# Layer-0 rotary scratch buffers, latent/rotary stage order, and the time of the second key operand's clearing and tail loads

A Trainium2 kernel in raw Bass, reviewed for correctness before it was run.

## The reference

~~~python
import numpy as np
import jax
import jax.numpy as jnp
def _softmax(x, axis=-1):
    return jax.nn.softmax(x, axis=axis)
def _gelu(x):
    return jax.nn.gelu(x, approximate=True)
def _silu(x):
    return jax.nn.silu(x)
def _sigmoid(x):
    return jax.nn.sigmoid(x)
def _layernorm(x, axis=-1, eps=1e-05):
    m = jnp.mean(x, axis=axis, keepdims=True)
    v = jnp.var(x, axis=axis, keepdims=True)
    return (x - m) / jnp.sqrt(v + eps)
def _scatter_add(tgt, idx, src, axis=0):
    return tgt.at[idx].add(src)
def _segment_sum(src, seg, n):
    return jax.ops.segment_sum(src, seg, n)
kernel_name = 'mk_adaln_d2_jaxref_r8_ef5b47'
def setup_inputs(seed: int=0):
    np.random.seed(seed)
    _w = jnp.asarray
    def _L0_attn_setup():
        import jax, jax.numpy as jnp
        import numpy as np
        D_MODEL = 128
        N_HEADS = 16
        HEAD_DIM = D_MODEL // N_HEADS
        KV_LATENT = 32
        LN_EPS = 1e-05
        def apply_rope(x):
            b, h, t, d = x.shape
            half = d // 2
            pos = jnp.arange(t, dtype=x.dtype)[:, None]
            inv_freq = 1.0 / 10000.0 ** (jnp.arange(half, dtype=x.dtype) / half)
            angles = pos * inv_freq[None, :]
            sin = jnp.sin(angles)[None, None]
            cos = jnp.cos(angles)[None, None]
            x1, x2 = (x[..., :half], x[..., half:])
            return jnp.concatenate([x1 * cos - x2 * sin, x1 * sin + x2 * cos], axis=-1)
        key = jax.random.key(seed)
        ks = jax.random.split(key, 6)
        d, L = (D_MODEL, KV_LATENT)
        s = 1.0 / np.sqrt(d)
        sl = 1.0 / np.sqrt(L)
        return {'x': jax.random.normal(ks[0], (2, 256, d), dtype=jnp.float32), 'W_q': jax.random.uniform(ks[1], (d, d), jnp.float32, -s, s), 'W_dkv': jax.random.uniform(ks[2], (d, L), jnp.float32, -s, s), 'W_uk': jax.random.uniform(ks[3], (L, d), jnp.float32, -sl, sl), 'W_uv': jax.random.uniform(ks[4], (L, d), jnp.float32, -sl, sl), 'W_o': jax.random.uniform(ks[5], (d, d), jnp.float32, -s, s), 'ln_gamma': jnp.ones((L,), jnp.float32), 'ln_beta': jnp.zeros((L,), jnp.float32)}
    _L0_attn_in = _L0_attn_setup()
    def _L0_ffn_setup():
        import jax, jax.numpy as jnp
        import numpy as np
        HIDDEN = 128
        NUM_EXPERTS = 8
        TOP_K = 2
        B, S = (4, 128)
        key = jax.random.key(seed)
        ks = jax.random.split(key, 8)
        H, E = (HIDDEN, NUM_EXPERTS)
        sc = lambda fan_in: 1.0 / np.sqrt(fan_in)
        x = jax.random.normal(ks[0], (B, S, H), dtype=jnp.float32)
        Wr = jax.random.uniform(ks[1], (H, E), minval=-sc(H), maxval=sc(H), dtype=jnp.float32)
        br = jax.random.uniform(ks[2], (E,), minval=-sc(H), maxval=sc(H), dtype=jnp.float32)
        W1 = jax.random.uniform(ks[3], (E, H, 2 * H), minval=-sc(H), maxval=sc(H), dtype=jnp.float32)
        b1 = jax.random.uniform(ks[4], (E, 2 * H), minval=-sc(H), maxval=sc(H), dtype=jnp.float32)
        W2 = jax.random.uniform(ks[5], (E, 2 * H, H), minval=-sc(2 * H), maxval=sc(2 * H), dtype=jnp.float32)
        b2 = jax.random.uniform(ks[6], (E, H), minval=-sc(2 * H), maxval=sc(2 * H), dtype=jnp.float32)
        return {'x': x, 'Wr': Wr, 'br': br, 'W1': W1, 'b1': b1, 'W2': W2, 'b2': b2}
    _L0_ffn_in = _L0_ffn_setup()
    _L0_c = _w((lambda *s: np.random.randn(*s).astype(np.float32) * 0.05)(4, 128))
    _L0_wmod = _w((lambda *s: np.random.randn(*s).astype(np.float32) * 0.05)(128, 6 * 128) * 128 ** (-0.5))
    def _L1_attn_setup():
        import jax, jax.numpy as jnp
        import numpy as np
        B, T, C, H = (2, 256, 128, 16)
        R = 32
        LORA_SCALE = 0.5
        HD = C // H
        def lora_linear(x, w, b, la, lb):
            return x @ w.T + b + LORA_SCALE * (x @ la.T @ lb.T)
        key = jax.random.key(seed)
        ks = jax.random.split(key, 8)
        std = 0.02
        return {'x': jax.random.normal(ks[0], (B, T, C), jnp.float32), 'w_attn': jax.random.normal(ks[1], (3 * C, C), jnp.float32) * std, 'b_attn': jnp.zeros((3 * C,), jnp.float32), 'la_attn': jax.random.normal(ks[2], (R, C), jnp.float32) * std, 'lb_attn': jax.random.normal(ks[3], (3 * C, R), jnp.float32) * std, 'w_proj': jax.random.normal(ks[4], (C, C), jnp.float32) * std, 'b_proj': jnp.zeros((C,), jnp.float32), 'la_proj': jax.random.normal(ks[5], (R, C), jnp.float32) * std, 'lb_proj': jax.random.normal(ks[6], (C, R), jnp.float32) * std}
    _L1_attn_in = _L1_attn_setup()
    def _L1_ffn_setup():
        import jax, jax.numpy as jnp
        import numpy as np
        K = 2
        CAP_FACTOR = 1.25
        key = jax.random.key(seed)
        ks = jax.random.split(key, 6)
        B, T, C, H, E = (8, 256, 128, 512, 8)
        return {'x': jax.random.normal(ks[0], (B, T, C), dtype=jnp.float32), 'Wr': jax.random.normal(ks[1], (C, E), dtype=jnp.float32) * 0.02, 'W1': jax.random.normal(ks[2], (E, C, H), dtype=jnp.float32) * 0.02, 'b1': jax.random.normal(ks[3], (E, H), dtype=jnp.float32) * 0.02, 'W2': jax.random.normal(ks[4], (E, H, C), dtype=jnp.float32) * 0.02, 'b2': jax.random.normal(ks[5], (E, C), dtype=jnp.float32) * 0.02}
    _L1_ffn_in = _L1_ffn_setup()
    _L1_c = _w((lambda *s: np.random.randn(*s).astype(np.float32) * 0.05)(4, 128))
    _L1_wmod = _w((lambda *s: np.random.randn(*s).astype(np.float32) * 0.05)(128, 6 * 128) * 128 ** (-0.5))
    _d = {'L0_attn_x': _L0_attn_in['x'], 'L0_attn_W_q': _L0_attn_in['W_q'], 'L0_attn_W_dkv': _L0_attn_in['W_dkv'], 'L0_attn_W_uk': _L0_attn_in['W_uk'], 'L0_attn_W_uv': _L0_attn_in['W_uv'], 'L0_attn_W_o': _L0_attn_in['W_o'], 'L0_attn_ln_gamma': _L0_attn_in['ln_gamma'], 'L0_attn_ln_beta': _L0_attn_in['ln_beta'], 'L0_ffn_Wr': _L0_ffn_in['Wr'], 'L0_ffn_br': _L0_ffn_in['br'], 'L0_ffn_W1': _L0_ffn_in['W1'], 'L0_ffn_b1': _L0_ffn_in['b1'], 'L0_ffn_W2': _L0_ffn_in['W2'], 'L0_ffn_b2': _L0_ffn_in['b2'], 'L0_c': _L0_c, 'L0_wmod': _L0_wmod, 'L1_attn_w_attn': _L1_attn_in['w_attn'], 'L1_attn_b_attn': _L1_attn_in['b_attn'], 'L1_attn_la_attn': _L1_attn_in['la_attn'], 'L1_attn_lb_attn': _L1_attn_in['lb_attn'], 'L1_attn_w_proj': _L1_attn_in['w_proj'], 'L1_attn_b_proj': _L1_attn_in['b_proj'], 'L1_attn_la_proj': _L1_attn_in['la_proj'], 'L1_attn_lb_proj': _L1_attn_in['lb_proj'], 'L1_ffn_Wr': _L1_ffn_in['Wr'], 'L1_ffn_W1': _L1_ffn_in['W1'], 'L1_ffn_b1': _L1_ffn_in['b1'], 'L1_ffn_W2': _L1_ffn_in['W2'], 'L1_ffn_b2': _L1_ffn_in['b2'], 'L1_c': _L1_c, 'L1_wmod': _L1_wmod}
    _x0 = _d['L0_attn_x']
    _d['L0_attn_x'] = jax.random.normal(jax.random.fold_in(jax.random.key(seed), 1), (4, 512, 128), dtype=_x0.dtype)
    del _x0
    return _d
def reference(L0_attn_x, L0_attn_W_q, L0_attn_W_dkv, L0_attn_W_uk, L0_attn_W_uv, L0_attn_W_o, L0_attn_ln_gamma, L0_attn_ln_beta, L0_ffn_Wr, L0_ffn_br, L0_ffn_W1, L0_ffn_b1, L0_ffn_W2, L0_ffn_b2, L0_c, L0_wmod, L1_attn_w_attn, L1_attn_b_attn, L1_attn_la_attn, L1_attn_lb_attn, L1_attn_w_proj, L1_attn_b_proj, L1_attn_la_proj, L1_attn_lb_proj, L1_ffn_Wr, L1_ffn_W1, L1_ffn_b1, L1_ffn_W2, L1_ffn_b2, L1_c, L1_wmod):
    def _L0_attn_ref(x, W_q, W_dkv, W_uk, W_uv, W_o, ln_gamma, ln_beta):
        import jax, jax.numpy as jnp
        import numpy as np
        D_MODEL = 128
        N_HEADS = 16
        HEAD_DIM = D_MODEL // N_HEADS
        KV_LATENT = 32
        LN_EPS = 1e-05
        def apply_rope(x):
            b, h, t, d = x.shape
            half = d // 2
            pos = jnp.arange(t, dtype=x.dtype)[:, None]
            inv_freq = 1.0 / 10000.0 ** (jnp.arange(half, dtype=x.dtype) / half)
            angles = pos * inv_freq[None, :]
            sin = jnp.sin(angles)[None, None]
            cos = jnp.cos(angles)[None, None]
            x1, x2 = (x[..., :half], x[..., half:])
            return jnp.concatenate([x1 * cos - x2 * sin, x1 * sin + x2 * cos], axis=-1)
        b, t, _ = x.shape
        q = (x @ W_q).reshape(b, t, N_HEADS, HEAD_DIM).transpose(0, 2, 1, 3)
        lat = x @ W_dkv
        mu = jnp.mean(lat, axis=-1, keepdims=True)
        var = jnp.mean(jnp.square(lat - mu), axis=-1, keepdims=True)
        lat = (lat - mu) * jax.lax.rsqrt(var + LN_EPS) * ln_gamma + ln_beta
        k = (lat @ W_uk).reshape(b, t, N_HEADS, HEAD_DIM).transpose(0, 2, 1, 3)
        v = (lat @ W_uv).reshape(b, t, N_HEADS, HEAD_DIM).transpose(0, 2, 1, 3)
        q = apply_rope(q)
        k = apply_rope(k)
        scores = jnp.einsum('bhqd,bhkd->bhqk', q, k) / jnp.sqrt(jnp.float32(HEAD_DIM))
        causal = jnp.tril(jnp.ones((t, t), dtype=bool))
        scores = jnp.where(causal[None, None], scores, -jnp.inf)
        attn = jax.nn.softmax(scores, axis=-1)
        out = jnp.einsum('bhqk,bhkd->bhqd', attn, v)
        out = out.transpose(0, 2, 1, 3).reshape(b, t, D_MODEL)
        return out @ W_o
    def _L0_ffn_ref(x, Wr, br, W1, b1, W2, b2):
        import jax, jax.numpy as jnp
        import numpy as np
        HIDDEN = 128
        NUM_EXPERTS = 8
        TOP_K = 2
        B, S = (4, 128)
        B_, S_, H = x.shape
        xf = x.reshape(-1, H)
        logits = xf @ Wr + br
        topk_w, topk_idx = jax.lax.top_k(logits, TOP_K)
        topk_w = jax.nn.softmax(topk_w, axis=-1)
        gate = jnp.sum(jax.nn.one_hot(topk_idx, NUM_EXPERTS, dtype=xf.dtype) * topk_w[..., None], axis=1)
        h = jax.nn.relu(jnp.einsum('th,ehf->etf', xf, W1) + b1[:, None, :])
        y = jnp.einsum('etf,efh->eth', h, W2) + b2[:, None, :]
        out = jnp.einsum('te,eth->th', gate, y)
        return out.reshape(B_, S_, H)
    def _L1_attn_ref(x, w_attn, b_attn, la_attn, lb_attn, w_proj, b_proj, la_proj, lb_proj):
        import jax, jax.numpy as jnp
        import numpy as np
        B, T, C, H = (2, 256, 128, 16)
        R = 32
        LORA_SCALE = 0.5
        HD = C // H
        def lora_linear(x, w, b, la, lb):
            return x @ w.T + b + LORA_SCALE * (x @ la.T @ lb.T)
        Bsz, Tlen, Cdim = x.shape
        qkv = lora_linear(x, w_attn, b_attn, la_attn, lb_attn)
        q, k, v = jnp.split(qkv, 3, axis=2)
        rs = lambda t: t.reshape(Bsz, Tlen, H, HD).transpose(0, 2, 1, 3)
        q, k, v = (rs(q), rs(k), rs(v))
        att = jnp.einsum('bhqd,bhkd->bhqk', q, k) * (1.0 / np.sqrt(HD))
        causal = jnp.tril(jnp.ones((Tlen, Tlen), dtype=bool))
        att = jnp.where(causal[None, None], att, -jnp.inf)
        att = jax.nn.softmax(att, axis=-1)
        y = jnp.einsum('bhqk,bhkd->bhqd', att, v)
        y = y.transpose(0, 2, 1, 3).reshape(Bsz, Tlen, Cdim)
        return lora_linear(y, w_proj, b_proj, la_proj, lb_proj)
    def _L1_ffn_ref(x, Wr, W1, b1, W2, b2):
        import jax, jax.numpy as jnp
        import numpy as np
        K = 2
        CAP_FACTOR = 1.25
        B, T, C = x.shape
        E = Wr.shape[1]
        capacity = int(T / E * CAP_FACTOR)
        probs = jax.nn.softmax(x @ Wr, axis=-1)
        topk_probs, topk_experts = jax.lax.top_k(probs, K)
        S = T * K
        e_flat = topk_experts.reshape(B, S)
        p_flat = topk_probs.reshape(B, S)
        x_rep = jnp.repeat(x, K, axis=1)
        onehot = jax.nn.one_hot(e_flat, E, dtype=jnp.int32)
        pos_all = jnp.cumsum(onehot, axis=1) - onehot
        pos = jnp.take_along_axis(pos_all, e_flat[..., None], axis=-1)[..., 0]
        keep = pos < capacity
        pos_c = jnp.minimum(pos, capacity - 1)
        b_idx = jnp.broadcast_to(jnp.arange(B)[:, None], (B, S))
        buf = jnp.zeros((E, B, capacity, C), dtype=x.dtype)
        buf = buf.at[e_flat, b_idx, pos_c].add(x_rep * keep[..., None].astype(x.dtype))
        h = jax.nn.relu(jnp.einsum('ebnc,ech->ebnh', buf, W1) + b1[:, None, None, :])
        y = jnp.einsum('ebnh,ehc->ebnc', h, W2) + b2[:, None, None, :]
        y_tok = y[e_flat, b_idx, pos_c]
        y_tok = y_tok * keep[..., None].astype(x.dtype) * p_flat[..., None]
        out = y_tok.reshape(B, T, K, C).sum(axis=2)
        return out
    x = L0_attn_x
    mod = (_silu(L0_c) @ L0_wmod).reshape(L0_c.shape[0], 6, 1, -1)
    sa, ca, ga, sb, cb, gb = (mod[:, 0], mod[:, 1], mod[:, 2], mod[:, 3], mod[:, 4], mod[:, 5])
    ga = (2 * (ga >= 0) - 1) * jnp.maximum(jnp.abs(ga), 0.25)
    gb = (2 * (gb >= 0) - 1) * jnp.maximum(jnp.abs(gb), 0.25)
    h = _layernorm(x, axis=-1) * (1 + ca) + sa
    x = x + ga * _L0_attn_ref(h, L0_attn_W_q, L0_attn_W_dkv, L0_attn_W_uk, L0_attn_W_uv, L0_attn_W_o, L0_attn_ln_gamma, L0_attn_ln_beta)
    h = _layernorm(x, axis=-1) * (1 + cb) + sb
    x = x + gb * _L0_ffn_ref(h, L0_ffn_Wr, L0_ffn_br, L0_ffn_W1, L0_ffn_b1, L0_ffn_W2, L0_ffn_b2)
    mod = (_silu(L1_c) @ L1_wmod).reshape(L1_c.shape[0], 6, 1, -1)
    sa, ca, ga, sb, cb, gb = (mod[:, 0], mod[:, 1], mod[:, 2], mod[:, 3], mod[:, 4], mod[:, 5])
    ga = (2 * (ga >= 0) - 1) * jnp.maximum(jnp.abs(ga), 0.25)
    gb = (2 * (gb >= 0) - 1) * jnp.maximum(jnp.abs(gb), 0.25)
    h = _layernorm(x, axis=-1) * (1 + ca) + sa
    x = x + ga * _L1_attn_ref(h, L1_attn_w_attn, L1_attn_b_attn, L1_attn_la_attn, L1_attn_lb_attn, L1_attn_w_proj, L1_attn_b_proj, L1_attn_la_proj, L1_attn_lb_proj)
    h = _layernorm(x, axis=-1) * (1 + cb) + sb
    x = x + gb * _L1_ffn_ref(h, L1_ffn_Wr, L1_ffn_W1, L1_ffn_b1, L1_ffn_W2, L1_ffn_b2)
    return x
_drawn_inputs = setup_inputs
def setup_inputs(seed=0):
    import zlib
    import numpy as np
    out = dict(_drawn_inputs(seed))
    spreads = {'L0_attn_ln_gamma': (1.0, 0.6),
     'L0_attn_ln_beta': (0.0, 0.712),
     'L1_attn_b_attn': (0.0, 0.8),
     'L1_attn_b_proj': (0.0, 0.335)}
    factors = {'L0_attn_W_q': 8.0,
     'L0_attn_W_dkv': 4.953,
     'L0_attn_W_uk': 8.0,
     'L0_attn_W_uv': 3.601,
     'L0_attn_W_o': 3.604,
     'L0_ffn_br': 5.948,
     'L0_ffn_b1': 8.0,
     'L0_ffn_b2': 8.0,
     'L1_attn_w_attn': 8.0,
     'L1_attn_la_attn': 8.0,
     'L1_attn_lb_attn': 8.0,
     'L1_attn_w_proj': 8.0,
     'L1_attn_la_proj': 8.0,
     'L1_attn_lb_proj': 8.0,
     'L1_ffn_Wr': 8.0,
     'L1_ffn_W1': 8.0,
     'L1_ffn_b1': 27.636,
     'L1_ffn_W2': 8.0,
     'L1_ffn_b2': 64.0}
    for name, (base, spread) in spreads.items():
        noise = np.random.default_rng([zlib.crc32(name.encode()), seed]).standard_normal(out[name].shape)
        drawn = base * np.exp(spread * noise) if base else spread * noise
        out[name] = jnp.asarray(drawn.astype(out[name].dtype))
    for name, factor in factors.items():
        out[name] = (out[name] * factor).astype(out[name].dtype)
    return out
~~~

## The kernel before

This version passed the check below.

Parts that the change does not touch are left out, as marked.

~~~python
from contextlib import ExitStack
import numpy as np
import concourse.bass as bass
from concourse import mybir
ALU = mybir.AluOpType
ACT = mybir.ActivationFunctionType
AX = mybir.AxisListType.X
F32 = mybir.dt.float32
BF16 = mybir.dt.bfloat16
U32 = mybir.dt.uint32
LAYERS = 2
B, T, C = 4, 512, 128
P = 128
NI = T // P
NT = B * NI
NH, HD = 16, 8
GH = 4
NG = NH // GH
STEPS = B * NG
LAT = 32
RANK = 32
NE = 8
FC = (2, 4)
CAPACITY = int(T / NE * 1.25)
EPS = 1e-5
SCALE = 1.0 / float(np.sqrt(HD))
FAR = 1e4
MASKED = -1e30
VW = HD + 1
VROW = NH * VW + 32 - VW
Q_PARTS = (0, 1, 0, 1, 0, 2)
K_PARTS = (0, 1, 1, 0, 2, 0)
MAX_ROW = HD * len(Q_PARTS)
HALF = 64
P_SLOTS = 20
W_SLOTS = 4
ST_UNITS = 10
PAIR_UNITS = (((0, 0, 0),), ((0, 1, 0), (0, 3, 384)), ((1, 0, 0),), ((1, 1, 0), (1, 3, 384)),
              ((0, 2, 0), (1, 2, 256)))
PACKS = dict(
# ... lines 41 to 48 left out
def build(nc, a, out):
    with ExitStack() as ctx:
        def sb(name, shape, dt=F32):
            return ctx.enter_context(nc.sbuf_tensor(name, shape, dt))
        def sem(name):
            return ctx.enter_context(nc.semaphore(name))
# ... lines 55 to 133 left out
        NS = NE * CAPACITY
# ... lines 135 to 141 left out
        bank = [ctx.enter_context(nc.psum_tensor(f"bank{i}", [P, 512], F32)) for i in range(3)]
        pair = [ctx.enter_context(nc.psum_tensor(f"pair{i}", [P, 2, 512], F32)) for i in range(2)]
        pvb = ctx.enter_context(nc.psum_tensor("pvb", [P, 512], F32))
        scr_q = nc.dram_tensor("scr_q", (B, NH, MAX_ROW + 3, T), BF16, kind="Internal").ap()
        scr_k = nc.dram_tensor("scr_k", (B, NH, MAX_ROW, T), BF16, kind="Internal").ap()
        scr_m = nc.dram_tensor("scr_m", (B, NG, 48, P), BF16, kind="Internal").ap()
        ld_x = [sem(f"ld_x{b}") for b in range(B)]
        ld = {pack: sem(f"ld_{pack}") for pack in PACKS}
        ld_mod, ld_moe, copied = sem("ld_mod"), sem("ld_moe"), sem("copied")
        ld_exp = [sem(f"ld_exp{k}") for k in range(W_SLOTS)]
        tail_q, tail_k = sem("tail_q"), [sem(f"tail_k{i}") for i in range(2)]
        pool_init = sem("pool_init")
        act_silu, dve_silu, setup = sem("act_silu"), sem("dve_silu"), sem("setup")
        factored, factors, updated = sem("factored"), sem("factors"), sem("updated")
        cleared = sem("cleared")
        pair_full = sem("pair_full")
        bank_full = sem("bank_full")
# ... lines 159 to 161 left out
        ln_xn, h_ready, latn_ready, latT_ready = sem("ln_xn"), sem("h_ready"), sem("latn_ready"), sem("latT_ready")
        rotated, biased, split, v_ready = sem("rotated"), sem("biased"), [sem(f"split_{n}") for n in "qk"], sem("v_ready")
        scr_done = [[sem(f"scr_{n}{b}") for b in range(B)] for n in "qk"]
        op_loaded = [[sem(f"op_loaded{i}_{g}") for g in range(NG)] for i in range(2)]
# ... lines 166 to 173 left out
        slots_ready, slotsT_ready = sem("slots_ready"), sem("slotsT_ready")
        buf_ready, slot_w_ready = sem("buf_ready"), sem("slot_w_ready")
        hidden1, yT_ready, y_turned, y_split = sem("hidden1"), sem("yT_ready"), sem("y_turned"), sem("y_split")
        summed, stored = sem("summed"), sem("stored")
        REDUCTIONS = (1, 3, 4, 6, 7)
        FIRST_MOD = [(0, 0), (0, 1)]
        OTHER_MOD = [(L, j) for L in range(LAYERS) for j in range(6) if (L, j) not in FIRST_MOD]
        w1_0 = w1[:].rearrange("p (e n) -> p e n", e=NE)
        w2_0 = w2[:].rearrange("p (e k n) -> p e k n", e=NE, k=FC[0])
        w1_1 = w1[:].rearrange("p (e n) -> p e n", e=W_SLOTS)
        w2_1 = w2[:].rearrange("p (e k n) -> p e k n", e=W_SLOTS, k=FC[1])
        block = ctx.enter_context(nc.Block())
        @block.sync
        def _(sp):
            xv = a["L0_attn_x"].rearrange("b (i p) c -> b p i c", p=P)
            def load(pack):
                sp.dma_start(packs[pack][:], a[pack]).then_inc(ld[pack], 16)
            load("first")
            sp.dma_start(x[:, 0:NI, :], xv[0]).then_inc(ld_x[0], 16)
            load("latent")
            load("rope")
            sp.dma_start(x[:, NI:2 * NI, :], xv[1]).then_inc(ld_x[1], 16)
            load("bits")
            sp.dma_start(scr_q[:, :, MAX_ROW:, :], a["zeros"]).then_inc(tail_q, 16)
            for par in range(2):
                rows = slice(par * HALF + MAX_ROW, (par + 1) * HALF)
                sp.dma_start(qop[rows], a["tail_q"]).then_inc(tail_q, 16)
            for i in range(2):
                sp.wait_ge(*((cleared, 1), (pool_init, 5))[i])
                for par in range(2):
                    rows = slice(par * HALF + MAX_ROW, (par + 1) * HALF)
                    sp.dma_start(kop[rows, i, par::2, :], a["tail_k"]).then_inc(tail_k[i], 16)
                if i == 0:
                    for b in range(2, B):
                        sp.dma_start(x[:, b * NI:(b + 1) * NI, :], xv[b]).then_inc(ld_x[b], 16)
                    sp.dma_start(wmod, a["wmod"]).then_inc(ld_mod, 16)
            def load_expert(e):
                k = e % W_SLOTS
                if e >= W_SLOTS:
                    sp.wait_ge(y_split, 5 * (e - W_SLOTS + 1))
                sp.dma_start(w1_1[:, k, :], a["L1_ffn_W1"][e]).then_inc(ld_exp[k], 16)
                sp.dma_start(w2_1[:, k], a["L1_ffn_W2"][e].rearrange("(k p) n -> p k n", p=P))\
                  .then_inc(ld_exp[k], 16)
            def write_parts(L, b):
                for n, (scr, order_) in enumerate(((scr_q, Q_PARTS), (scr_k, K_PARTS))):
                    sp.wait_ge(split[n], 4 * (L * B + b + 1))
                    for r, part in enumerate(order_):
                        sp.dma_start(scr[b, :, r * HD:(r + 1) * HD, :], parts[:, n, part, :])\
                          .then_inc(scr_done[n][b], 16)
            def load_operands(L, b):
                if L == 0 and b < 2:
                    sp.wait_ge(tail_q, 48)
                    sp.wait_ge(tail_k[b], 32)
                sp.wait_ge(scr_done[0][b], 96 * (L + 1))
                sp.wait_ge(scr_done[1][b], 96 * (L + 1))
                for g in range(NG):
                    gs = L * STEPS + b * NG + g
                    if gs >= 2 * NG:
                        sp.wait_ge(pv_done, gs - 2 * NG + 1)
                    for par in range(2):
                        heads = slice(g * GH + par, (g + 1) * GH, 2)
                        row = par * HALF
                        sp.dma_start(qop[row:row + MAX_ROW + 3, b % 2, 2 * g:2 * g + 2, :],
                                     scr_q[b, heads].rearrange("h r t -> r h t")).then_inc(op_loaded[b % 2][g], 16)
                        sp.dma_start(kop[row:row + MAX_ROW, b % 2, heads, :],
                                     scr_k[b, heads].rearrange("h r t -> r h t")).then_inc(op_loaded[b % 2][g], 16)
            for L in range(LAYERS):
                write_parts(L, 0)
                load_operands(L, 0)
                if L == 0:
                    load("rest")
                write_parts(L, 1)
                load_operands(L, 1)
                if L == 0:
                    sp.dma_start(w1_0, a["L0_ffn_W1"].rearrange("e p n -> p e n")).then_inc(ld_moe, 16)
                    sp.dma_start(w2_0.rearrange("p e k n -> p (e k) n"),
                                 a["L0_ffn_W2"].rearrange("e (k p) n -> p (e k) n", p=P)).then_inc(ld_moe, 16)
                write_parts(L, 2)
                if L == 1:
                    sp.wait_ge(acc_step, B * NE * NI)
                    for e in range(W_SLOTS):
                        load_expert(e)
                load_operands(L, 2)
                write_parts(L, 3)
                load_operands(L, 3)
            for e in range(W_SLOTS, NE):
                load_expert(e)
            ov = out.rearrange("b (i p) c -> b p i c", p=P)
            for b in range(B):
                sp.wait_ge(x_done, (2 * LAYERS - 1) * B + b + 1)
                sp.dma_start(ov[b], x[:, b * NI:(b + 1) * NI, :]).then_inc(stored, 16)
            sp.wait_ge(stored, 16 * B)
        @block.gpsimd
        def _(pool):
            nc.gpsimd.memset(negh[:], -0.5).then_inc(pool_init, 1)
            nc.gpsimd.memset(onesf[:], 1.0).then_inc(pool_init, 1)
            pool.wait_ge(pool_init, 2)
            def clear(k):
                if k == 0:
                    nc.gpsimd.memset(vaug[:], 1.0).then_inc(pool_init, 1)
                else:
                    nc.gpsimd.memset(kop[:, 1, (k - 1) * 8:k * 8, :], 0.0).then_inc(pool_init, 1)
            def stat(L, half, b):
                n = (2 * L + half) * B + b
                pool.wait_ge(ln_mv, NI * (n + 1))
                nc.gpsimd.tensor_scalar(ve[:, b, :], mv[:, b, :, 1], EPS, None, ALU.add).then_inc(ln_ve, 1)
                pool.wait_ge(ln_ve, n + 1)
                nc.gpsimd.tensor_tensor(rstd[:, b, :], ve[:, b, :], negh[:], ALU.pow).then_inc(ln_rstd, 1)
            def lat(b):
                pool.wait_ge(lat_mv, NI * (b + 1))
                nc.gpsimd.tensor_scalar(lve[:], lmv[:, :, 1], EPS, None, ALU.add).then_inc(lat_ve, 1)
                pool.wait_ge(lat_ve, b + 1)
                nc.gpsimd.tensor_tensor(lrstd[:], lve[:], negh[:], ALU.pow).then_inc(lat_rstd, 1)
            def max_turn(L, s):
# ... lines 288 to 293 left out
                for par in range(2):
                    row = par * HALF + MAX_ROW
                    pool.dma_start(qop[row:row + 3, b % 2, 2 * g:2 * g + 2, :].rearrange("p j (i q) -> p (j i) q", i=NI),
                                   src[par]).then_inc(m_in[g], 16)
            work = dict(clear=clear, stat=stat, lat=lat, max_turn=max_turn)
            for name, *at in ORDER:
                if name in work:
                    work[name](*at)
        @block.scalar
        def _(act):
            nb = [0]
            def next_bank():
                nb[0] += 1
                act.wait_ge(bank_full, nb[0])
                return bank[(nb[0] - 1) % 3]
            def silus():
                act.wait_ge(ld["first"], 16)
                nc.scalar.activation(silu[:, 0, :], cT[:], ACT.Exp, scale=-1.0).then_inc(act_silu, 1)
# ... lines 312 to 320 left out
            def gate_factors(L, half):
                src = next_bank()
                nc.scalar.activation(gates[:, L * B:(L + 1) * B, half, :],
                                     src[:].rearrange("p (b c) -> p b c", b=B), ACT.Copy).then_inc(factors, 1)
            def lat_turn(b):
                src = next_bank()
                act.wait_ge(ld["latent"], 16)
                nc.scalar.activation(latT[:], src[0:LAT, :], ACT.Identity, scale=lnlat[:, 0:1],
                                     bias=lnlat[:, 1:2]).then_inc(latT_ready, 1)
            def bias_qk(b):
                for n in range(2):
                    src = next_bank()
                    act.wait_ge(split[n], 4 * (B + b))
                    nc.scalar.activation(full[:, n, :], src[:], ACT.Identity, bias=bqk[:, n:n + 1])\
                        .then_inc(biased, 1)
            def split_part(L, b, n, k):
# ... lines 337 to 339 left out
                if k == 0:
                    if L == 0:
                        act.wait_ge(rotated, 6 * b + 3 * n + 3)
                    else:
                        act.wait_ge(biased, 2 * b + n + 1)
                    if L * B + b:
                        act.wait_ge(scr_done[n][(b - 1) % B], 96 * (L + (b > 0)))
                    nc.scalar.activation(parts[:, n, 0, :], full[:, n, :], ACT.Copy).then_inc(split[n], 1)
                else:
                    act.wait_ge(split[n], base + 2)
                    nc.scalar.activation(parts[:, n, 1, :], rot[:, n, :], ACT.Copy).then_inc(split[n], 1)
            def scores_k(L, s, u):
                src = next_bank()
# ... lines 353 to 416 left out
        def _(pe):
# ... lines 418 to 427 left out
            def next_bank(*reader):
# ... lines 429 to 433 left out
                return bank[n]
            def modulation(which):
                pe.wait_ge(dve_silu, 3)
                if which == 0:
                    pe.wait_ge(ld["first"], 16)
                else:
                    pe.wait_ge(ld_mod, 16)
                u = next_pair(setup, 2 * which + 1)
                for L, j in FIRST_MOD if which == 0 else OTHER_MOD:
# ... lines 443 to 447 left out
            def gate_factors(L, half):
# ... lines 449 to 453 left out
                last.then_inc(bank_full, 1)
            def low_rank():
                pe.wait_ge(ld["rest"], 16)
                u = next_pair(updated, 2)
                mm(u[:, 0, 0:3 * C], la_attn[:], lb_attn[:], start=True, stop=True)
                mm(u[:, 1, 0:C], la_proj[:], lb_proj[:], start=True, stop=True).then_inc(pair_full, 1)
            def turn(L, half, b):
# ... lines 461 to 465 left out
                last.then_inc(bank_full, 1)
            def lat(b):
                if b == 0:
                    pe.wait_ge(ld["latent"], 16)
# ... lines 470 to 474 left out
                last.then_inc(pair_full, 1)
            def rotate_q(b):
                u = next_pair(rotated, 6 * b + 2)
                for v in range(2):
                    last = mm(u[:, v, :], wq[:, v, :], hT[:, b * T:(b + 1) * T], start=True, stop=True)
                last.then_inc(pair_full, 1)
            def lat_turn(b):
                dst = next_bank(latT_ready, b + 1)
                pe.wait_ge(latn_ready, NI * (b + 1))
                for i in range(NI):
                    last = nc.tensor.transpose(dst[0:LAT, i * P:(i + 1) * P], latn[:, i, :], ident[:])
                last.then_inc(bank_full, 1)
            def rotate_k(b):
                u = next_pair(rotated, 6 * b + 5)
                pe.wait_ge(latT_ready, b + 1)
# ... lines 490 to 492 left out
            def bias_qk(b):
# ... lines 494 to 496 left out
                for v in range(2):
                    dst = next_bank(biased, 2 * b + v + 1)
                    mm(dst[:], wqkv[:, v * C:(v + 1) * C], hT[:, b * T:(b + 1) * T],
                       start=True, stop=True).then_inc(bank_full, 1)
            def values(L, b):
                u = next_pair(v_ready, NI * (L * B + b + 1))
                for i in range(NI):
# ... lines 504 to 713 left out
        def _(v):
            V = nc.vector
# ... lines 716 to 721 left out
            def tiles_of(b):
                return slice(b * NI, (b + 1) * NI)
            def silus():
                v.wait_ge(act_silu, 1)
                V.tensor_scalar(silu[:, 1, :], silu[:, 0, :], 1.0, None, ALU.add).then_inc(dve_silu, 1)
                v.wait_ge(dve_silu, 1)
                V.reciprocal(silu[:, 0, :], silu[:, 1, :]).then_inc(dve_silu, 1)
                v.wait_ge(dve_silu, 2)
                V.tensor_tensor(silu[:, 2, :], cT[:], silu[:, 0, :], ALU.mult).then_inc(dve_silu, 1)
            def modulation(which):
                u = next_pair()
                for L, j0, j1 in ((0, 0, 2),) if which == 0 else ((0, 2, 6), (1, 0, 6)):
# ... lines 734 to 736 left out
                if which == 0:
                    v.wait_ge(copied, 1)
                    V.tensor_scalar(modT[:, 0, 1, :], modT[:, 0, 1, :], 1.0, None, ALU.add).then_inc(setup, 1)
                else:
                    v.wait_ge(copied, 3)
                    V.tensor_scalar(modT[:, 0, 4, :], modT[:, 0, 4, :], 1.0, None, ALU.add).then_inc(setup, 1)
                    V.tensor_scalar(modT[:, 1, 1::3, :], modT[:, 1, 1::3, :], 1.0, None, ALU.add).then_inc(setup, 1)
                    g, sign, size = modT[:, :, 2::3, :], gsign[:], gsize[:]
                    V.tensor_scalar(sign, g, 0.0, 2.0, ALU.is_ge, ALU.mult).then_inc(factored, 1)
                    v.wait_ge(factored, 1)
                    V.scalar_tensor_tensor(out=size, in0=sign, scalar=-1.0, in1=g,
                                           op0=ALU.add, op1=ALU.mult).then_inc(factored, 1)
                    v.wait_ge(factored, 2)
                    V.tensor_scalar(size, size, 0.25, None, ALU.max).then_inc(factored, 1)
                    v.wait_ge(factored, 3)
                    V.scalar_tensor_tensor(out=g, in0=sign, scalar=-1.0, in1=size,
                                           op0=ALU.add, op1=ALU.mult).then_inc(factored, 1)
            def clear_first():
                V.memset(kop[:, 0, :, :], 0.0).then_inc(cleared, 1)
            def low_rank():
                u = next_pair()
                v.wait_ge(ld["rest"], 16)
                V.scalar_tensor_tensor(out=wqkv[:], in0=u[:, 0, 0:3 * C], scalar=0.5, in1=wqkv[:],
                                       op0=ALU.mult, op1=ALU.add).then_inc(updated, 1)
                V.scalar_tensor_tensor(out=wo[:, 1, :], in0=u[:, 1, 0:C], scalar=0.5, in1=wo[:, 1, :],
                                       op0=ALU.mult, op1=ALU.add).then_inc(updated, 1)
            def stat(L, half, b):
                n = (2 * L + half) * B + b
                if n < B:
                    v.wait_ge(ld_x[b], 16)
                else:
                    v.wait_ge(x_done, n - B + 1)
# ... lines 769 to 774 left out
            def norm(L, half, b):
# ... lines 776 to 778 left out
                for i in range(NI):
                    t = b * NI + i
                    V.tensor_scalar(xn[:, t, :], x[:, t, :], mv[:, b, i, 0:1], rstd[:, b, i:i + 1],
                                    ALU.subtract, ALU.mult).then_inc(ln_xn, 1)
            def lat(b):
                u = next_pair()
                if b:
# ... lines 786 to 788 left out
                v.wait_ge(lat_copied, b + 1)
                for i in range(NI):
                    V.bn_stats(lstats[:, i, :], latc[:, i, :]).then_inc(lat_stat, 1)
                for i in range(NI):
                    v.wait_ge(lat_stat, NI * b + i + 1)
                    V.bn_aggr(lmv[:, i, :], lstats[:, i, :]).then_inc(lat_mv, 1)
            def lat_norm(b):
                v.wait_ge(lat_mv, NI * (b + 1))
                v.wait_ge(lat_rstd, b + 1)
                if b:
                    v.wait_ge(latT_ready, b)
                for i in range(NI):
                    V.tensor_scalar(latn[:, i, :], latc[:, i, :], lmv[:, i, 0:1], lrstd[:, i:i + 1],
                                    ALU.subtract, ALU.mult).then_inc(latn_ready, 1)
            def split_part(L, b, n, k):
                if k % 2 == 0:
                    return
                base = 4 * (L * B + b)
                v.wait_ge(split[n], base + k)
                if k == 1:
                    V.tensor_tensor(rot[:, n, :], full[:, n, :], parts[:, n, 0, :], ALU.subtract).then_inc(split[n], 1)
                else:
                    V.tensor_tensor(parts[:, n, 2, :], rot[:, n, :], parts[:, n, 1, :], ALU.subtract)\
                        .then_inc(split[n], 1)
            def rotate(b, n):
                u = next_pair()
                done = 6 * b + 3 * n
                if b or n:
                    v.wait_ge(split[0], 4 * (b + n))
                if b:
                    v.wait_ge(split[1], 4 * b)
                if b == n == 0:
                    v.wait_ge(ld["rope"], 16)
                V.tensor_tensor(rot[:, 0, :], u[:, 0, :], cosT[:], ALU.mult).then_inc(rotated, 1)
                V.tensor_tensor(rot[:, 1, :], u[:, 1, :], sinT[:], ALU.mult).then_inc(rotated, 1)
                v.wait_ge(rotated, done + 2)
                V.tensor_tensor(full[:, n, :], rot[:, 0, :], rot[:, 1, :], ALU.add).then_inc(rotated, 1)
            def rotate_q(b):
                rotate(b, 0)
            def rotate_k(b):
                rotate(b, 1)
            def values(L, b):
                u = next_pair()
                if L * B + b == 0:
                    v.wait_ge(pool_init, 3)
                dst = vaug[:, tiles_of(b), 0:NH * VW].rearrange("p i (h k) -> p i h k", k=VW)[:, :, :, 0:HD]
                src = u[:, 0, :].rearrange("p (i h k) -> p i h k", i=NI, h=NH)
                for i in range(NI):
                    if L == 0:
                        V.tensor_copy(dst[:, i], src[:, i]).then_inc(v_ready, 1)
                    else:
                        V.tensor_tensor(dst[:, i], src[:, i], bv[:].rearrange("p (h k) -> p h k", k=HD), ALU.add)\
                            .then_inc(v_ready, 1)
            def scores_q(L, s, k):
                u = next_pair()
                gs = L * STEPS + s
                nm = negmax[:, s % 2]
                if k == 0 and gs >= 2:
                    v.wait_ge(msplit, 4 * (gs - 1))
                pr = k // 2
                if k == 4:
                    V.tensor_reduce(nm[:, :, :, 1], u[:].rearrange("p j (r n) -> p r j n", r=2), AX, ALU.max,
                                    negate=True).then_inc(reduced, 1)
                    split_max(gs)
# ... lines 853 to 869 left out
            def normalise(L, s):
# ... lines 871 to 879 left out
                V.tensor_tensor(dst, uv[:, :, :, 0:HD], rec[:].unsqueeze(3).to_broadcast([P, NI, GH, HD]),
                                ALU.mult).then_inc(o_step, 1)
            def residual(src, L, half, b):
                n = (2 * L + half) * B + b + 1
                gb = gates[:, L * B + b, half, :].unsqueeze(1).to_broadcast([P, NI, C])
                if b == 0:
                    v.wait_ge(factors, 2 * L + half + 1)
                if n > 1:
                    v.wait_ge(x_done, n - 1)
                V.tensor_tensor(upd[:], src, gb, ALU.mult).then_inc(gated, 1)
                v.wait_ge(gated, n)
                xb = x[:, tiles_of(b), :]
                V.tensor_tensor(xb, xb, upd[:], ALU.add).then_inc(x_done, 1)
            def project(L, b):
                residual(next_pair()[:, 0, :].rearrange("p (i c) -> p i c", i=NI), L, 0, b)
            def logits(L, b):
# ... lines 896 to 898 left out
                if L == 0:
                    if b == 0:
                        v.wait_ge(ld["rest"], 16)
                    V.tensor_tensor(lg[:, ts, :], lgp, br[:].unsqueeze(1).to_broadcast([P, NI, NE]), ALU.add)\
                        .then_inc(logits_read, 1)
                    v.wait_ge(logits_read, b + 1)
# ... lines 905 to 929 left out
            def route(L, b):
# ... lines 931 to 946 left out
                if L == 1:
                    V.tensor_tensor(sel[:, ts], oh[:, 0, ts], oh[:, 1, ts], ALU.add).then_inc(chosen, 1)
                    v.wait_ge(chosen, 2 * b + 1)
                    V.tensor_scalar(away[:, ts], sel[:, ts], -FAR, FAR, ALU.mult, ALU.add).then_inc(chosen, 1)
                for k in range(2):
                    r(V.tensor_tensor(oh[:, k, ts], oh[:, k, ts], bc(wts[k]), ALU.mult))
                V.tensor_tensor(gate[:, ts], oh[:, 0, ts], oh[:, 1, ts], ALU.add).then_inc(gate_ready, 1)
            def gate_turn(b):
                u = next_pair()
# ... lines 956 to 962 left out
            def position(b):
                u = next_pair()
                v.wait_ge(chosen, 2 * (b + 1))
                V.tensor_tensor(pos[:, tiles_of(b)], u[:, 0, 0:NI * NE].rearrange("p (t e) -> p t e", e=NE),
                                away[:, tiles_of(b)], ALU.add).then_inc(pos_ready, 1)
            def outputs(n):
                b, e = divmod(n, NE)
# ... lines 970 to 973 left out
                for i in range(NI):
# ... lines 975 to 977 left out
                    V.scalar_tensor_tensor(out=acc[:, t, :], in0=u[:, 0, i * C:(i + 1) * C],
                                           scalar=gate[:, t, e:e + 1], in1=acc[:, t, :],
                                           op0=ALU.mult, op1=ALU.add).then_inc(acc_step, 1)
            def gate_residual(b):
                v.wait_ge(acc_step, NI * NE * (b + 1))
# ... lines 983 to 996 left out
            def split_rows(b):
                v.wait_ge(ln_xn, NI * (3 * B + b + 1))
                if b < 2:
                    v.wait_ge(scr_done[b][B - 1], 96 * LAYERS)
                    v.wait_ge(split[b], 4 * LAYERS * B)
                else:
                    v.wait_ge(buf_ready, 2 * (b - 1))
                    v.wait_ge(xsplit, 4 * (b - 1))
                src = xn[:, tiles_of(b), :].rearrange("p i c -> p (i c)")
                dst, res = parts[:, b % 2], rot[:, b % 2, :]
                V.tensor_copy(dst[:, 0, :], src).then_inc(xsplit, 1)
                v.wait_ge(xsplit, 4 * b + 1)
# ... lines 1009 to 1023 left out
            def slot_weights(b):
                u = next_pair()
                V.tensor_reduce(slot_w[0:CAPACITY, :, b], u[0:CAPACITY, 0, 0:3 * NE].rearrange("p (e k) -> p e k", e=NE),
                                AX, ALU.add).then_inc(slot_w_ready, 1)
            def expert_turn(e):
                v.wait_ge(y_turned, e + 1)
# ... lines 1030 to 1032 left out
                else:
                    v.wait_ge(y_split, 5 * e)
                y, res, dst = full[0:CAPACITY, 0, :], rot[0:CAPACITY, 0, :], parts[0:CAPACITY, e % 2]
                V.tensor_tensor(y.rearrange("p (b c) -> p b c", b=B),
                                pvb[0:CAPACITY, :].rearrange("p (b c) -> p b c", b=B),
                                slot_w[0:CAPACITY, e, :].unsqueeze(2).to_broadcast([CAPACITY, B, C]), ALU.mult)\
                    .then_inc(y_split, 1)
                v.wait_ge(y_split, 5 * e + 1)
# ... lines 1041 to 1047 left out
            def finish(b):
                v.wait_ge(summed, b + 1)
                residual(pair[b // 2][:, b % 2, :].rearrange("p (i c) -> p i c", i=NI), 1, 1, b)
            work = dict(silus=silus, modulation=modulation, clear_first=clear_first,
                        low_rank=low_rank, stat=stat, norm=norm, lat=lat, rotate_q=rotate_q, lat_norm=lat_norm,
                        rotate_k=rotate_k, split_part=split_part, values=values, scores_q=scores_q, normalise=normalise,
                        project=project, logits=logits, route=route,
                        gate_turn=gate_turn, acc_start=acc_start, position=position, outputs=outputs,
                        gate_residual=gate_residual, split_gates=split_gates, split_rows=split_rows,
                        fill_slots=fill_slots, slot_weights=slot_weights, expert_turn=expert_turn, finish=finish)
            for name, *at in ORDER:
                if name in work:
                    work[name](*at)
def with_extras(base, extras):
    out, k = [], 0
    for n, stage in enumerate(base):
        out.append(stage)
        upto = len(extras) * (n + 1) // len(base)
        out += extras[k:upto]
        k = upto
    return out
def norm_stages(L, half, b):
    return [("stat", L, half, b), ("norm", L, half, b), ("turn", L, half, b)]
def split_stages(L, b, n):
    return [("split_part", L, b, n, k) for k in range(4)]
def input_stages(L, b):
    if L == 0:
        return [("lat", b), ("rotate_q", b), ("lat_norm", b)] + split_stages(L, b, 0) + \
               [("lat_turn", b), ("rotate_k", b)] + split_stages(L, b, 1) + [("values", L, b)]
    queries, keys = split_stages(L, b, 0), split_stages(L, b, 1)
    return [("bias_qk", b)] + [stage for two in zip(queries, keys) for stage in two] + [("values", L, b)]
def routing_stages(L, b):
    out = norm_stages(L, 1, b) + [("logits", L, b), ("route_exp", L, b), ("route", L, b)]
    return out + ([("gate_turn", b), ("acc_start", b)] if L == 0 else [("position", b)])
LEAD = 3
def attention_step(L, s, extras):
    base = []
    later = {0: 0, 2: 1, 4: 2, 6: 3, 8: 4}
    for u in range(ST_UNITS):
        base.append(("scores_k", L, s, u))
        if u in later and s + LEAD < STEPS:
            base.append(("scores_q", L, s + LEAD, later[u]))
        if u == 3 and s + LEAD - 1 < STEPS:
            base.append(("max_turn", L, s + LEAD - 1))
        if s and u == 3:
            base.append(("weigh", L, s - 1))
        if s and u == 4:
            base.append(("weigh_copy", L, s - 1))
        if s and u == 7:
            base.append(("normalise", L, s - 1))
    return with_extras(base, extras)
def first_scores(L):
    out = []
    for s in range(LEAD):
        out += [("scores_q", L, s, k) for k in range(5)]
        if s:
            out.append(("max_turn", L, s - 1))
    return out
def attention_stages(L, more):
    out = []
    pending = []
    for s in range(STEPS):
        extras = list(more.get(s, []))
        b, r = divmod(s, NG)
        if b:
            done = routing_stages(L, b - 1)
            extras += {0: [], 1: [("out_turn", L, b - 1)], 2: [("project", L, b - 1)] + done[:1],
                       3: done[1:4]}[r]
        if r == 0 and b > 1:
            extras = routing_stages(L, b - 2)[4:] + extras
        out += attention_step(L, s, extras)
    return out
def tail_stages(L):
    last = routing_stages(L, B - 1)
    return ([("weigh", L, STEPS - 1), ("weigh_copy", L, STEPS - 1)],
            routing_stages(L, B - 2)[4:] + [("normalise", L, STEPS - 1), ("out_turn", L, B - 1),
                                            ("project", L, B - 1)] + last)
def order():
    n = [norm_stages(0, 0, b) for b in range(B)]
    out = [("silus",)] + n[0][:1] + [("modulation", 0), ("clear", 0)] + n[0][1:] + [("clear_first",)]
    one, two = input_stages(0, 0), input_stages(0, 1)
    out += one[:2] + n[1][:1] + one[2:7] + n[1][1:] + one[7:9] + [("clear", 1), ("clear", 2)] + one[9:] + two[:3]
    factors = [("modulation", 1)] + [("gate_factors", L, half) for L in range(LAYERS) for half in range(2)]
    out += with_extras(first_scores(0), two[3:] + n[2] + n[3] + factors + [("low_rank",)])
    out += attention_stages(0, {0: input_stages(0, 2)[:7], 1: input_stages(0, 2)[7:],
                                4: input_stages(0, 3)[:7], 5: input_stages(0, 3)[7:]})
    now, tail = tail_stages(0)
    out += now
    groups = []
    for b in range(B):
        for e in range(NE):
            nth = b * NE + e
            if nth == 0:
                groups.append([("hidden", 0)])
            groups.append(([("hidden", nth + 1)] if nth + 1 < B * NE else []) + [("outputs", nth)])
    flat = groups[0]
    g = groups[1:]
    later = [[("gate_residual", b)] + norm_stages(1, 0, b) + input_stages(1, b) for b in range(B)]
    flat += sum(with_extras(g[0:NE], [[t] for t in tail]), [])
    flat += sum(with_extras(g[NE:2 * NE], [[t] for t in later[0]]), [])
    first = first_scores(1)
    cut = len(first) // 2
    flat += sum(with_extras(g[2 * NE:3 * NE], [[t] for t in later[1] + first[:cut]]), [])
    flat += sum(with_extras(g[3 * NE:], [[t] for t in later[2] + first[cut:]]), [])
    out += flat
    out += attention_stages(1, {0: later[3][:5], 1: later[3][5:10], 2: later[3][10:]})
    now, tail = tail_stages(1)
    def dispatch(b):
        return [("split_gates", b), ("split_rows", b), ("fill_slots", b), ("dispatch", b, 0), ("dispatch", b, 1)] + \
               [("slots_turn", b, i) for i in range(NI)] + [("slot_weights", b)]
    out += with_extras(now + dispatch(0) + dispatch(1), tail[:-len(routing_stages(1, B - 1)) + 3])
    out += with_extras(dispatch(2), tail[-len(routing_stages(1, B - 1)) + 3:])
    out += dispatch(3)
    out += [("expert_hidden", 0), ("expert_out", 0), ("expert_hidden", 1)]
    for e in range(NE):
# ... lines 1163 to 1167 left out
        out.append(("combine", e))
    return out + [("finish", b) for b in range(B)]
ORDER = order()
def kernel(**inputs):
# ... lines 1172 to 1176 left out
    arrays = {k: ins[k] for k in ("L0_attn_x", "L0_ffn_W1", "L0_ffn_W2", "L1_ffn_W1", "L1_ffn_W2")}
    arrays["wmod"] = np.stack([ins["L0_wmod"], ins["L1_wmod"]], 1)
    swap = np.arange(C).reshape(NH, 2, HD // 2)[:, ::-1].reshape(C)
    def beside(*parts):
        return np.concatenate(parts, 1)
    items = dict(
        cT=np.concatenate([ins["L0_c"], ins["L1_c"]]).T, wmod_first=ins["L0_wmod"][:, :2 * C],
# ... lines 1184 to 1207 left out
    items["cosT"] = np.tile(cos, (C // half, 1)).astype(f32)
    items["sinT"] = np.tile(np.concatenate([-sin, sin]), (NH, 1)).astype(f32)
# ... lines 1210 to 1221 left out
    aps = {k: nc.dram_tensor(f"in_{k}", x.shape, mybir.dt.from_np(x.dtype), kind="ExternalInput").ap()
           for k, x in arrays.items()}
    out = nc.dram_tensor("out_0", (B, T, C), F32, kind="ExternalOutput").ap()
# ... lines 1225 to 1228 left out
~~~

## The change

The change shortens the start of layer 0. Rotation of queries and of keys each gets its own half of `full` and `rot`, so neither waits for the other's three-way split. `lat_norm` and `lat_turn` move ahead, so the key rotation can start while the query split is still running. The second half of the Pool clearing of `kop[:, 1]`, and the tail loads that need all of it, move later, so the first block's operands reach the scores sooner.

~~~diff
--- before.py
+++ after.py
@@ -197,17 +197,17 @@
             sp.dma_start(scr_q[:, :, MAX_ROW:, :], a["zeros"]).then_inc(tail_q, 16)
             for par in range(2):
                 rows = slice(par * HALF + MAX_ROW, (par + 1) * HALF)
                 sp.dma_start(qop[rows], a["tail_q"]).then_inc(tail_q, 16)
-            for i in range(2):
-                sp.wait_ge(*((cleared, 1), (pool_init, 5))[i])
+            def key_tails(i):
                 for par in range(2):
                     rows = slice(par * HALF + MAX_ROW, (par + 1) * HALF)
                     sp.dma_start(kop[rows, i, par::2, :], a["tail_k"]).then_inc(tail_k[i], 16)
-                if i == 0:
-                    for b in range(2, B):
-                        sp.dma_start(x[:, b * NI:(b + 1) * NI, :], xv[b]).then_inc(ld_x[b], 16)
-                    sp.dma_start(wmod, a["wmod"]).then_inc(ld_mod, 16)
+            sp.wait_ge(cleared, 1)
+            key_tails(0)
+            for b in range(2, B):
+                sp.dma_start(x[:, b * NI:(b + 1) * NI, :], xv[b]).then_inc(ld_x[b], 16)
+            sp.dma_start(wmod, a["wmod"]).then_inc(ld_mod, 16)
             def load_expert(e):
                 k = e % W_SLOTS
                 if e >= W_SLOTS:
                     sp.wait_ge(y_split, 5 * (e - W_SLOTS + 1))
@@ -241,8 +241,10 @@
                 write_parts(L, 0)
                 load_operands(L, 0)
                 if L == 0:
                     load("rest")
+                    sp.wait_ge(pool_init, 5)
+                    key_tails(1)
                 write_parts(L, 1)
                 load_operands(L, 1)
                 if L == 0:
                     sp.dma_start(w1_0, a["L0_ffn_W1"].rearrange("e p n -> p e n")).then_inc(ld_moe, 16)
@@ -812,18 +814,16 @@
                         .then_inc(split[n], 1)
             def rotate(b, n):
                 u = next_pair()
                 done = 6 * b + 3 * n
-                if b or n:
-                    v.wait_ge(split[0], 4 * (b + n))
                 if b:
-                    v.wait_ge(split[1], 4 * b)
+                    v.wait_ge(split[n], 4 * b)
                 if b == n == 0:
                     v.wait_ge(ld["rope"], 16)
-                V.tensor_tensor(rot[:, 0, :], u[:, 0, :], cosT[:], ALU.mult).then_inc(rotated, 1)
-                V.tensor_tensor(rot[:, 1, :], u[:, 1, :], sinT[:], ALU.mult).then_inc(rotated, 1)
+                V.tensor_tensor(full[:, n, :], u[:, 0, :], cosT[:], ALU.mult).then_inc(rotated, 1)
+                V.tensor_tensor(rot[:, n, :], u[:, 1, :], sinT[:], ALU.mult).then_inc(rotated, 1)
                 v.wait_ge(rotated, done + 2)
-                V.tensor_tensor(full[:, n, :], rot[:, 0, :], rot[:, 1, :], ALU.add).then_inc(rotated, 1)
+                V.tensor_tensor(full[:, n, :], full[:, n, :], rot[:, n, :], ALU.add).then_inc(rotated, 1)
             def rotate_q(b):
                 rotate(b, 0)
             def rotate_k(b):
                 rotate(b, 1)
@@ -1071,10 +1071,11 @@
 def split_stages(L, b, n):
     return [("split_part", L, b, n, k) for k in range(4)]
 def input_stages(L, b):
     if L == 0:
-        return [("lat", b), ("rotate_q", b), ("lat_norm", b)] + split_stages(L, b, 0) + \
-               [("lat_turn", b), ("rotate_k", b)] + split_stages(L, b, 1) + [("values", L, b)]
+        queries, keys = split_stages(L, b, 0), split_stages(L, b, 1)
+        return [("lat", b), ("lat_norm", b), ("rotate_q", b), ("lat_turn", b)] + queries[:2] + \
+               [("rotate_k", b)] + queries[2:] + keys + [("values", L, b)]
     queries, keys = split_stages(L, b, 0), split_stages(L, b, 1)
     return [("bias_qk", b)] + [stage for two in zip(queries, keys) for stage in two] + [("values", L, b)]
 def routing_stages(L, b):
     out = norm_stages(L, 1, b) + [("logits", L, b), ("route_exp", L, b), ("route", L, b)]
@@ -1123,13 +1124,13 @@
             routing_stages(L, B - 2)[4:] + [("normalise", L, STEPS - 1), ("out_turn", L, B - 1),
                                             ("project", L, B - 1)] + last)
 def order():
     n = [norm_stages(0, 0, b) for b in range(B)]
-    out = [("silus",)] + n[0][:1] + [("modulation", 0), ("clear", 0)] + n[0][1:] + [("clear_first",)]
+    out = [("silus",)] + n[0][:1] + [("modulation", 0), ("clear", 0)] + n[0][1:] + n[1][:1] + [("clear_first",)]
     one, two = input_stages(0, 0), input_stages(0, 1)
-    out += one[:2] + n[1][:1] + one[2:7] + n[1][1:] + one[7:9] + [("clear", 1), ("clear", 2)] + one[9:] + two[:3]
+    out += one[:7] + n[1][1:] + one[7:9] + [("clear", 1)] + one[9:] + two[:2] + [("clear", 2)]
     factors = [("modulation", 1)] + [("gate_factors", L, half) for L in range(LAYERS) for half in range(2)]
-    out += with_extras(first_scores(0), two[3:] + n[2] + n[3] + factors + [("low_rank",)])
+    out += with_extras(first_scores(0), two[2:] + n[2] + n[3] + factors + [("low_rank",)])
     out += attention_stages(0, {0: input_stages(0, 2)[:7], 1: input_stages(0, 2)[7:],
                                 4: input_stages(0, 3)[:7], 5: input_stages(0, 3)[7:]})
     now, tail = tail_stages(0)
     out += now
~~~

## The check

The check is the build for the chip, then a run in the instruction-level simulator with its race detector on. The run must end, and the outputs must be finite and agree with the reference within bounds. The ways it can end:

A. it passes
B. a data race: two accesses to the same memory (SBUF, PSUM or DRAM) that nothing orders, a PSUM bank conflict among them
C. a semaphore race: a wait that different increments can meet, or an increment or clear that is not ordered with a wait and can change what the wait sees
D. deadlock or hang: instructions wait on each other for ever, whether the build finds the cycle, the simulator stops, or the run times out
E. NaN or inf turns up in an output or on the way
F. wrong values: finite, but they differ from the reference by more than the check allows
G. a read of memory that was never written or still holds another tile's data, or an access out of bounds
H. the build refuses the kernel: no space, an operand or instruction that the hardware rules do not allow, or a check of the builder such as low-precision accumulation
I. the chip stops the program with an error

## The review, before the run

**`full` and `rot` (highest risk).** `rotate(b, n)` now writes `full[:, n, :]` and `rot[:, n, :]` and nothing in the other half. Outside `rotate`, their earlier readers are the four split steps: ACT copies `full`, DVE subtracts from it, ACT copies `rot`, DVE subtracts from that. Each step adds 1 to `split[n]`, so block b-1 ends at 4b. `v.wait_ge(split[n], 4 * b)` therefore covers every reader of `full[:, n, :]` and `rot[:, n, :]`. At b=0 the two halves are disjoint, so dropping `split[0]` from the key rotation loses nothing.

**Inside `rotate`.** The two products raise `rotated` to `done + 2`, and the in-place add waits for exactly that. Input and output of the add are the same elements, as in `residual`. ACT step 0 waits for `6 * b + 3 * n + 3`, which is the add. DVE step 1 overwrites `rot[:, n]` only after ACT's step 0, so after the add has read it. The value is still `u0*cos + u1*sin`.

**PSUM pairs.** Both PSUM reads are still the first two `rotated` increments. The releases `6 * b + 2` and `6 * b + 5` in PE stay right. PE and DVE both take pairs in `ORDER`, so the `pair_full` indices match after reordering. The same holds for banks between PE and ACT.

**Stage order.** The new chain is DVE `lat_norm`, PE `lat_turn`, ACT `latT`, PE `rotate_k`, and each stage needs only earlier stages. `latT` is rewritten for block b after PE waits `latn_ready`. DVE raises that after `values(b-1)`, which had waited for PE's matmuls on the old `latT`. `latn` is still guarded by `latT_ready >= b`. The slices cover all 14 stages once: `one[:7]`, `one[7:9]`, `one[9:]`; `two[:2]`, `two[2:]`; `[:7]` and `[7:]` for blocks 2 and 3.

**Moved `stat(0,0,1)` and `clear_first`.** DVE now needs `ld_x[1]` before it raises `cleared`. SP issues that load before `sp.wait_ge(cleared, 1)`, so there is no cycle. `norm(0,0,0)` sits between the two statistics, so the first block's results are finished.

**`kop[:, 1]`.** `pool_init` counts 2 constants, `vaug`, then two halves of `kop`, so 5 means everything is cleared. SP waits for 5 before `key_tails(1)`, and `load_operands(0, 1)` waits for `tail_k[1] >= 32`, two DMAs of 16. PE sees this buffer only after `op_loaded[1]`.

**Deadlock through SP.** SP blocks on `pool_init` 5 after the block-0 operands and `rest` are issued. Pool reaches `clear(2)` after `lat(1)`, which needs only block-1 input, `hT` and earlier stages. Scores for steps 0–2 need `op_loaded[0]`. Block 1's splits need `scr_done[n][0]`, already issued. Scores for step 4 first appear in attention step 1. `split_part(0, 2, ...)` needs `write_parts(0, 1)`, which follows once block 1's splits are done.

**Lost transitive waits.** Block-0 operands no longer come after `pool_init` 5. `vaug` and `onesf` are still covered by `values`, which waits for 3, and `v_ready`; `negh` is covered by Pool's own wait for 2.

**Least trusted place.** Formerly DVE's rotary-table wait preceded `lat_norm(0)`, hence also PE's `rotate_k(0)`. Now `rotate_k(0)` comes after the `latent` load but not necessarily after `rope`. This matters only if its weight lies in the `rope` pack, whose contents are not shown. `rotate_q` already ran with only the `latent` wait, and `cosT`/`sinT` are the natural contents of `rope`. `values(0,0)` stays behind `rope` because its pair waits for `rotated >= 2`.

**Other checks.** Shapes, dtypes and instruction kinds are unchanged. No new memory is read before it is written.

Chances: A 90%, B 4%, C 1%, D 2%, E 0.5%, F 1%, G 0.5%, H 0.5%, I 0.5%.

Forecast: A.

## The result

The version passed the check.

## Which parts matter

Each of these was run through the same check:

- the change without its part at lines 206 to 209 (from `if i == 0:`) of the kernel before: deadlocked ("DeadlockException: Deadlock detected! / simulate(): machine quiescent with 8 timeline(s) still parked — deadlock: /   core 0 I-1983: parked on SemWait { wait: SyncWait { sync_type: semaphore, id: 155, ant_name: Some("op_loaded0_0"), wait_mode: sem_ge_imm, wait_value: Some(64), wait_reg: None }, receive_overhead_ns: 12 }")
- the change without its part at lines 816 to 825 (from `if b or n:`) of the kernel before: deadlocked ("DeadlockException: Deadlock detected! / simulate(): machine quiescent with 41 timeline(s) still parked — deadlock: /   core 0 I-1972: parked on DeviceAcquire { device: Engine { engine: PE, component: WAIT_STAGE }, role: OTHER, parts: DeviceParts { mask: 65535, mode: 0 } }")

## Why

**The rotation's scratch and the new stage order depend on each other.** The old `rotate` used `rot[:, 0, :]` and `rot[:, 1, :]` for both values of `n`. The key rotation therefore had to wait for the whole query split with `v.wait_ge(split[0], 4 * (b + n))`.

The new order puts `rotate_k` between `queries[:2]` and `queries[2:]`. In VectorE's program `split_part` with k = 1 comes first, then `rotate_k`, then `split_part` with k = 3. For block 0 the first two split steps bring `split[0]` to 2, and ScalarE's k = 2 step would add only the third. The fourth increment belongs to VectorE's own k = 3 step, which stands after `rotate_k`. With the old wait for 4, VectorE would wait for itself.

The run without the part at lines 816 to 825 deadlocked with 41 timelines parked. Its printed line shows PE stuck acquiring its wait stage. That VectorE is the root is read from the code and from the count of `split[0]`; the printed line does not name it.

**Why the narrower wait is safe.** Within `full` and `rot`, the new rotation and the split steps keep query data in half 0 and key data in half 1. `v.wait_ge(split[n], 4 * b)` covers all four split steps of the previous block, which are the readers of `full[:, n]` and `rot[:, n]` after the add. Inside a block, ScalarE's k = 0 step waits for `6 * b + 3 * n + 3`, which is the final add. `rot[:, n]` is overwritten at k = 1 only after that step.

The two products raise `rotated` to `done + 2` before the add reads them. That wait is needed even on one engine: the Trainium skill's "VectorE: DVE Perf Modes" page says the drain between instructions does not make a same-engine read after write safe. Dropping the wait while keeping the shared `rot` would let `rotate_k` overwrite `rot[:, 0]` under ScalarE's k = 2 read (not run).

**The first key tails.** The new code calls `key_tails(0)` after `sp.wait_ge(cleared, 1)`. Putting back only `if i == 0:` and its body leaves those lines inside `key_tails` and removes the only call with 0. Then `tail_k[0]` gets no increment.

After `write_parts(0, 0)`, SP reaches `load_operands(0, 0)` and would stop at `sp.wait_ge(tail_k[b], 32)`, in code order before the DMAs that raise `op_loaded[0][0]`. That run deadlocked with a timeline parked on `op_loaded0_0` at 64, which is four DMAs of 16. The counts and the code order support this chain.

**The second key tails.** `pool_init` reaches 5 after two constants, `vaug` and the two halves of `kop[:, 1]`. SP waits for 5, calls `key_tails(1)`, and only later meets the wait for `tail_k[1]` in `load_operands(0, 1)`. Pool reaches `clear(2)` after `lat(1)`, which needs nothing that SP issues beyond that wait. Calling `key_tails(1)` after `load_operands(0, 1)` would make SP wait for its own later DMAs. Omitting the wait for 5 would leave the tail rows unordered with Pool's memsets. Neither was run.

**The earlier statistics.** `stat(0, 0, 1)` now precedes `clear_first` on VectorE, so `cleared` depends on `ld_x[1]`. SP issues that load before it waits for `cleared`, so there is no cycle.

**Not settled.** The runs do not isolate the moves of `lat_norm`, `stat` and `clear(2)`. Part of the body of PE's `rotate_k` and the body of `next_pair` are left out, as are the `rope` pack's contents. For those places only the pass of the whole version speaks. No run shows a gain in time.

## On a chip

The pass does not show that the new order shortens the start on a chip; no time is shown. The Trainium skill's "SBUF — State Buffer" page says VectorE instructions in a 2-port mode and GpSimd instructions lock each other out of a shared port pair, so the moved Pool memsets may cost differently there.

## The review in hindsight

The forecast of A was right. The deciding step was "Each step adds 1 to `split[n]`, so block b-1 ends at 4b", joined to the disjoint halves of `full` and `rot`. The count of `pool_init` and the placing of SP's wait before `load_operands(0, 1)` closed the other main risk.

One gap is real. The review says "dropping `split[0]` from the key rotation loses nothing", which treats the narrower wait as harmless. It does not say that the new order requires it: with `rotate_k` ahead of `queries[2:]`, the old wait for 4 asks for an increment that VectorE makes later in its own program. The run without that part deadlocked. Setting `queries[:2]` and `queries[2:]` beside the old `4 * (b + n)` shows this before any run.

## What to carry to other kernels

When a stage moves between the steps of another stage, count for every wait in it which increments come earlier in the waiting engine's own program; a wait that cannot be met without one that the same engine makes later never ends. Where a narrower wait rests on separate scratch buffers, check that the new wait covers every earlier reader and writer of the region now written. When a loop is turned into a helper with calls, check that each former trip still has a call, and that it stands before the issuing engine's own first wait on its semaphore.
